# A change to a kernel

A Trainium2 kernel in raw Bass. Each change is traced through the code before it is run; then its result is given, and at the end why.

## The inputs

From the reference program:

~~~python
kernel_name = 'mk_conv_preact_d4_conv_nchw8_r4_adc212'
~~~

The reference program's inputs, by name, type and shape:

~~~text
x: float32 [2, 8, 256, 256]
L0_conv_w1: float32 [8, 256, 1024]
L0_conv_b1: float32 [8, 1024]
L0_conv_w2: float32 [8, 1024, 256]
L0_conv_b2: float32 [8, 256]
L1_conv_weight: float32 [8, 8, 3, 3]
L1_conv_bias: float32 [8]
L2_conv_w1: float32 [8, 256, 1024]
L2_conv_b1: float32 [8, 1024]
L2_conv_w2: float32 [8, 1024, 256]
L2_conv_b2: float32 [8, 256]
L3_conv_w1: float32 [8, 256, 1024]
L3_conv_b1: float32 [8, 1024]
L3_conv_w2: float32 [8, 1024, 256]
L3_conv_b2: float32 [8, 256]
~~~

## The kernel

This version passes the check below.

~~~python
from contextlib import ExitStack
import concourse.bass as bass
import concourse.mybir as mybir
F32 = mybir.dt.float32
F32R = mybir.dt.float32r
ALU = mybir.AluOpType
ACT = mybir.ActivationFunctionType
AX = mybir.AxisListType
B, C, N, D, H = 2, 8, 256, 256, 1024
PART = 128
DC = D // PART
NC = N // PART
TOK = B * N
HT = H // PART
NPAIR = C // 2
LAYERS = 3
EXPERTS = LAYERS * C
BCOLS = C * HT + C * DC
GN_EPS = 1e-5
RING = 4
KS = 3
ROWS = PART // C
OUTR = ROWS - (KS - 1)
NBLK = -(-D // OUTR)
LASTROW = D + 2 - ROWS
NP = N + 2
TILES = -(-NBLK // 2)
CRING = 3
DP = D + 2
BOTH = tuple(range(B))
CROSSED = (C - 2, C - 1, C, C + 1)
PASSES = ([(E, BOTH) for E in range(C - 2)]
          + [(E, (b,)) for pair in (CROSSED[0:2], CROSSED[2:4]) for b in range(B) for E in pair]
          + [(E, BOTH) for E in range(C + 2, EXPERTS)])
UNITS = HT * len(PASSES)
def pass_of(E, b):
    return next(p for p, (e, bs) in enumerate(PASSES) if e == E and b in bs)
def first_pass(E):
    return pass_of(E, 0)
def last_pass(E):
    return pass_of(E, B - 1)
def unit(p, t):
    return HT * p + t
def halved(p):
    return len(PASSES[p][1]) == 1
def width(p):
    return N * len(PASSES[p][1])
SPLITS = [(p, b) for p, (E, bs) in enumerate(PASSES) for b in bs]
def split_no(p, b):
    return SPLITS.index((p, b))
def evicted_by(p):
    return DC * (p + 1)
P6, P7, P8, P9, P10, P11, P12, P13 = (pass_of(E, b) for pair in (CROSSED[0:2], CROSSED[2:4])
                                      for b in range(B) for E in pair)
def split_steps():
    at = {}
    for p, b in SPLITS[2:]:
        if p in (P6, P7):
            at[unit(p - 1, 2)] = (p, b)
        elif p == P8:
            at[unit(P6, 5)] = (p, b)
        elif p == P9:
            at[unit(P7, 5)] = (p, b)
        elif p == P11:
            at[unit(P10, 4)] = (p, b)
        elif p == P13:
            at[unit(P12, 4)] = (p, b)
        elif p not in (P10, P12):
            at[unit(p - 1, 2 + 2 * b)] = (p, b)
    return at
def weight_steps():
    at = {}
    for E in range(1, EXPERTS):
        p = first_pass(E) - 1
        steps = [unit(p, t) for t in range(HT)]
        if E == C:
            steps = [unit(P9, t) for t in (4, 5, 6, 7)] + [unit(P10, t) for t in (0, 1, 2, 3)]
        elif E == C + 1:
            steps = [unit(P10, t) for t in (4, 5, 6, 7)] + [unit(P11, t) for t in (1, 3, 5, 7)]
        for k, u in enumerate(steps):
            at.setdefault(u, []).append((E, k))
    return at
SPLIT_AT = split_steps()
WEIGHTS_AT = weight_steps()
EARLY = 6
CONV_AT = {unit(P8, 7): (0,), unit(P9, 0): (1, 2, 3), unit(P9, 1): (4, 5), unit(P9, 3): (6, 7, 8), unit(P9, 4): (9,),
           unit(P10, 7): (10,), unit(P11, 0): (11, 12, 13), unit(P11, 1): (14, 15), unit(P11, 3): (16, 17, 18),
           unit(P11, 4): (19,)}
FIRST_TILES = {min(u for u in CONV_AT if CONV_AT[u][0] // TILES == b) - 1: b * TILES for b in range(B)}
def usual(p):
    return dict(sums=unit(p, 0), aggregate=unit(p, 1), mean=unit(p, 3), variance=unit(p, 5), eps=unit(p, 6),
                scale=unit(p, 7))
JOBS = [
    (0, BOTH, -1, {}),
    (2, BOTH, -1, dict(sums=4, aggregate=5, mean=7, variance=8, eps=8, scale=9)),
    (4, BOTH, -1, usual(2)),
    (0, BOTH, 0, usual(3)),
    (6, BOTH, -1, usual(4)),
    (2, BOTH, 0, usual(5)),
    (4, BOTH, 0, usual(P7)),
    (6, (0,), 0, dict(early=unit(P7, 6), sums=unit(P8, 2), aggregate=unit(P8, 2), mean=unit(P8, 3),
                      variance=unit(P8, 4), eps=unit(P8, 5), scale=unit(P8, 5))),
    (0, (0,), 0.5, dict(sums=unit(P9, 7), aggregate=unit(P9, 7), mean=unit(P9, 7), variance=unit(P9, 7),
                        eps=unit(P9, 7), scale=unit(P9, 7))),
    (6, (1,), 0, dict(early=unit(P10, 0), sums=unit(P10, 2), aggregate=unit(P10, 2), mean=unit(P10, 3),
                      variance=unit(P10, 4), eps=unit(P10, 5), scale=unit(P10, 5))),
    (0, (1,), 0.5, dict(sums=unit(P11, 7), aggregate=unit(P11, 7), mean=unit(P11, 7), variance=unit(P11, 7),
                        eps=unit(P11, 7), scale=unit(P11, 7))),
    (2, BOTH, 0.5, usual(P12)),
    (4, BOTH, 0.5, usual(pass_of(10, 0))),
    (6, BOTH, 0.5, usual(pass_of(12, 0))),
    (0, BOTH, 1, usual(pass_of(14, 0))),
    (2, BOTH, 1, usual(pass_of(16, 0))),
    (4, BOTH, 1, usual(pass_of(18, 0))),
    (6, BOTH, 1, usual(pass_of(20, 0))),
]
NJOBS = len(JOBS)
CONV_JOBS = {b: [J for J, (e, bs, of, _) in enumerate(JOBS) if of == 0 and b in bs] for b in range(B)}
LAST_CONV_JOB = {b: max(CONV_JOBS[b]) for b in range(B)}
def jobs_at(stage, u):
    return [J for J, job in enumerate(JOBS) if job[3].get(stage) == u]
def job_of(E, b):
    f, e = divmod(E, C)
    of = (-1, 0.5, 1)[f]
    return next(J for J, job in enumerate(JOBS) if job[2] == of and job[0] == e - e % 2 and b in job[1])
def weighed(J):
    return sum(len(job[1]) for job in JOBS[:J])
def rows_back(k):
    d, end = OUTR * k, min(OUTR * (k + 1), D)
    j = d - LASTROW + 1 if k == NBLK - 1 else 1
    parts = []
    while d < end:
        c = d // PART
        n = min(end, (c + 1) * PART) - d
        parts.append((j, n, c, d % PART))
        d, j = d + n, j + n
    return parts
PIECES_BACK = sum(len(rows_back(k)) for k in range(NBLK))
def blocks(q):
    b, i = divmod(q, TILES)
    return b, slice(2 * i, min(2 * i + 2, NBLK))
def tile_width(q):
    b, own = blocks(q)
    return own.stop - own.start
def build(nc, x, w1, b1, w2, b2, cw, cb, out):
    x1_dram = nc.dram_tensor("x1_scratch", (C, DP, TOK), F32, kind="Internal").ap()
    with ExitStack() as ctx:
        def sb(name, shape, dt=F32, where=ctx):
            return where.enter_context(nc.sbuf_tensor(name, shape, dt))
        def bank(name):
            return ctx.enter_context(nc.psum_tensor(name, [PART, 512], F32))
        def sem(name):
            return ctx.enter_context(nc.semaphore(name))
        XT = sb("XT", [PART, DC, B, C, N])
        W1raw = sb("W1raw", [PART, DC, H])
        W2raw = sb("W2raw", [PART, HT, D])
        W1h = sb("W1h", [PART, 2, DC, H], F32R)
        W1l = sb("W1l", [PART, 2, DC, H], F32R)
        W2h = sb("W2h", [PART, 2, HT, D], F32R)
        W2l = sb("W2l", [PART, 2, HT, D], F32R)
        Xh = sb("Xh", [PART, 2, DC, B, N], F32R)
        with ExitStack() as use:
            XN = sb("XN", [PART, 2, DC, B, N], F32, use)
        Xl = sb("Xl", [PART, 2, DC, B, N], F32R)
        ident = sb("ident", [PART, PART])
        ones_mean = sb("ones_mean", [PART, PART])
        half = sb("half", [PART, B])
        gelu_table = sb("gelu_table", [PART, B])
        bias_rows = sb("bias_rows", [BCOLS, LAYERS, PART])
        BT = sb("BT", [PART, LAYERS * BCOLS])
        BN = sb("BN", [PART, 2, B, 2, 6])
        MV = sb("MV", [PART, B, 2])
        MEAN = sb("MEAN", [PART, B])
        DM = sb("DM", [PART, B])
        Q = sb("Q", [PART, B])
        VE = sb("VE", [PART, B])
        RS = sb("RS", [PART, B])
        ST = sb("ST", [PART, NJOBS, 2 * B])
        CST = sb("CST", [PART, 2 * B])
        conv_rep = sb("conv_rep", [PART, C, KS * KS])
        conv_out = sb("conv_out", [PART, C * KS * KS])
        member = sb("member", [PART, NPAIR, 2, ROWS])
        group = sb("group", [PART, NPAIR])
        of_group = sb("of_group", [PART, NPAIR, 2])
        conv_bias = sb("conv_bias", [PART, 1])
        conv_mean = sb("conv_mean", [PART, 1])
        conv_abs = sb("conv_abs", [PART, C * KS * KS])
        conv_sum = sb("conv_sum", [PART, 1])
        conv_neg = sb("conv_neg", [PART, C, KS * KS])
        conv_sign = sb("conv_sign", [PART, C, KS * KS])
        diag = sb("diag", [PART, KS, C, ROWS])
        mask = sb("mask", [PART, KS, ROWS])
        band_tap = sb("band_tap", [PART, KS, ROWS, C])
        band_sum = sb("band_sum", [PART, ROWS, C])
        BAND = sb("BAND", [PART, KS, ROWS, C], F32R)
        with ExitStack() as use:
            CN = sb("CN", [PART, CRING, 2, NP], F32, use)
        Cl = sb("Cl", [PART, CRING, 2, NP], F32R)
        Ch = sb("Ch", [PART, CRING, 2, NP], F32R)
        with ExitStack() as use:
            NAT = sb("NAT", [PART, NPAIR, B, 2, NC, D], F32, use)
        with ExitStack() as use:
            XFIN = sb("XFIN", [PART, 2, DC, B, N], F32, use)
            OUTT = sb("OUTT", [PART, B, NC, D], F32, use)
        XC = sb("XC", [PART, B, NBLK, NP])
        with ExitStack() as use:
            HR = sb("HR", [PART, RING, TOK], F32, use)
        Hl = sb("Hl", [PART, RING, TOK], F32R)
        Hh = sb("Hh", [PART, RING, TOK], F32R)
        G1 = [bank(f"G1_{i}") for i in range(2)]
        ACC = [[bank(f"ACC_{i}_{m}") for m in range(DC)] for i in range(2)]
        STAT = bank("STAT")
        TR = bank("TR")
        ROT = [ACC[1][0], ACC[1][1], ACC[0][0], ACC[0][1]]
        x_first = [sem(f"x_first{i}") for i in range(2 * B)]
        x_in = [sem(f"x_in{g}") for g in range(1, NPAIR)]
        w1_in, w2_in, bias_in, conv_in = sem("w1_in"), sem("w2_in"), sem("bias_in"), sem("conv_in")
        consts, diag_zero = sem("consts"), sem("diag_zero")
        in_tr, in_evac_act, in_evac_dve = sem("in_tr"), sem("in_evac_act"), sem("in_evac_dve")
        bias_tr, bias_t = sem("bias_tr"), sem("bias_t")
        bn_done, mv_done, mean_mm, dm_done = sem("bn_done"), sem("mv_done"), sem("mean_mm"), sem("dm_done")
        q_done, var_mm, ve_done, rs_done, st_done = (sem("q_done"), sem("var_mm"), sem("ve_done"), sem("rs_done"),
                                                     sem("st_done"))
        whi, wlo = sem("whi"), sem("wlo")
        xn_done, xhi, xlo = sem("xn_done"), sem("xhi"), sem("xlo")
        g1_done, gelu_done, hhi, hlo, g2_done = (sem("g1_done"), sem("gelu_done"), sem("hhi"), sem("hlo"),
                                                 sem("g2_done"))
        evicted = sem("evicted")
        prep = sem("prep")
        x1_out, xc_in = sem("x1_out"), sem("xc_in")
        x1_last = [[sem(f"x1_last{e}{b}") for b in range(B)] for e in range(2)]
        xc_last = [sem(f"xc_last{b}") for b in range(B)]
        cst_done, pads = sem("cst_done"), sem("pads")
        cn_done, chi, clo, conv_mm, cbiased, cadded = (sem("cn_done"), sem("chi"), sem("clo"), sem("conv_mm"),
                                                       sem("cbiased"), sem("cadded"))
        x2_in = [sem(f"x2_in{b}") for b in range(B)]
        out_tr, out_evac = sem("out_tr"), sem("out_evac")
        out_st = [sem(f"out_st{b}") for b in range(B)]
        block = ctx.enter_context(nc.Block())
        def wait(eng, s, value):
            if value > 0:
                eng.wait_ge(s, value)
        def acc(p, m):
            return ACC[p % 2][m][:, 0:width(p)]
        def conv_bank(q):
            return (ACC[1 if q % TILES < EARLY else 0] + [TR])[q % TILES % CRING]
        def bank_of(i):
            return ROT[i] if i < 4 else ROT[i % 2] if i < 8 else TR
        def evacuated(i):
            return (in_evac_dve, i // 2 - 2) if i % 2 == 0 else (in_evac_act, i // 2 + 3)
        def same_slot(p):
            E, bs = PASSES[p]
            return [pass_of(E - 2, b) for b in bs] if E >= 2 else []
        @block.sync
        def _(sp):
            def load_x(g):
                for b in range(B):
                    sp.dma_start(NAT[:, g, b], x[b, 2 * g:2 * g + 2].rearrange("e (c p) d -> p e c d", p=PART)
                                 ).then_inc(x_in[g - 1], 16)
            def load_w1(E):
                f, e = divmod(E, C)
                wait(sp, wlo, 8 * E - 4)
                sp.dma_start(W1raw[:], w1[f][e].rearrange("(c p) h -> p c h", p=PART)).then_inc(w1_in, 16)
            def load_w2(E):
                f, e = divmod(E, C)
                wait(sp, wlo, 8 * E)
                sp.dma_start(W2raw[:], w2[f][e].rearrange("(t p) d -> p t d", p=PART)).then_inc(w2_in, 16)
            for i in range(2 * B):
                e, b = divmod(i, B)
                sp.dma_start(NAT[:, 0, b, e], x[b, e].rearrange("(c p) d -> p c d", p=PART)).then_inc(x_first[i], 16)
            load_w1(0)
            for f in range(LAYERS):
                sp.dma_start(bias_rows[0:C * HT, f, :], b1[f].rearrange("e (t p) -> (e t) p", p=PART)
                             ).then_inc(bias_in, 16)
                sp.dma_start(bias_rows[C * HT:BCOLS, f, :], b2[f].rearrange("e (c p) -> (e c) p", p=PART)
                             ).then_inc(bias_in, 16)
            load_w2(0)
            load_x(1)
            load_w1(1)
            for i in range(C):
                sp.dma_start(conv_rep[i:PART:C], cw[:, i].rearrange("o a b -> o (a b)").unsqueeze(0)
                             .broadcast_to([ROWS, C, KS * KS])).then_inc(conv_in, 16)
            sp.dma_start(conv_out[:], cw.rearrange("o i a b -> o (i a b)").unsqueeze(0)
                         .broadcast_to([ROWS, C, C * KS * KS])).then_inc(conv_in, 16)
            sp.dma_start(conv_bias[:], cb.unsqueeze(0).unsqueeze(2).broadcast_to([ROWS, C, 1])
                         ).then_inc(conv_in, 16)
            load_x(2)
            load_w2(1)
            load_x(3)
            def store_x1(e, bs, done):
                sp.wait_ge(evicted, evicted_by(pass_of(e, bs[-1])))
                cols = slice(bs[0] * N, (bs[-1] + 1) * N)
                rows = x1_dram[e, :, cols].rearrange("r (b n) -> r b n", n=N)
                for i, b in enumerate(bs):
                    sp.dma_start(rows[1:D + 1, i].rearrange("(c p) n -> p c n", p=PART), XT[:, :, b, e]
                                 ).then_inc(done, 16)
                sp.dma_start(rows[0:1], XT[0:1, 0, bs[0]:bs[-1] + 1, e]).then_inc(done, 16)
                sp.dma_start(rows[D + 1:DP], XT[PART - 1:PART, DC - 1, bs[0]:bs[-1] + 1, e]).then_inc(done, 16)
            def load_xc(e, bs, stored, value, done):
                if e == 0:
                    sp.wait_ge(in_tr, B * C)
                sp.wait_ge(stored, value)
                all_rows = slice(e, PART, C)
                written, further = slice(e, OUTR * C, C), slice(OUTR * C + e, PART, C)
                last = NBLK - 1
                for b in bs:
                    rows = x1_dram[e, :, b * N:(b + 1) * N]
                    sp.dma_start(XC[written, b, 0:last, 1:N + 1],
                                 rows[0:OUTR * last].rearrange("(k j) n -> j k n", j=OUTR)).then_inc(done, 16)
                    sp.dma_start(XC[further, b, 0:last - 1, 1:N + 1],
                                 rows[OUTR:OUTR * last].rearrange("(k j) n -> j k n", j=OUTR)[0:KS - 1]
                                 ).then_inc(done, 16)
                    sp.dma_start(XC[further, b, last - 1, 1:N + 1], rows[OUTR * last:OUTR * last + KS - 1]
                                 ).then_inc(done, 16)
                    sp.dma_start(XC[all_rows, b, last, 1:N + 1], rows[LASTROW:DP]).then_inc(done, 16)
            def give_back(q):
                b, own = blocks(q)
                sp.wait_ge(cadded, q + 1)
                for k in range(own.start, own.stop):
                    for j, n, c, p0 in rows_back(k):
                        sp.dma_start(XT[p0:p0 + n, c, b].rearrange("p o n -> p (o n)"),
                                     XC[j * C:(j + n) * C, b, k, 1:N + 1]).then_inc(x2_in[b], 16)
            for E in range(2, C + 1):
                if E >= 3:
                    store_x1(E - 3, BOTH, x1_out)
                load_w1(E)
                if E >= 3:
                    load_xc(E - 3, BOTH, x1_out, 64 * (E - 2), xc_in)
                load_w2(E)
            for e in (C - 2, C - 1):
                store_x1(e, (0,), x1_last[e - C + 2][0])
                load_xc(e, (0,), x1_last[e - C + 2][0], 48, xc_last[0])
            for q in range(TILES):
                give_back(q)
            store_x1(C - 2, (1,), x1_last[0][1])
            load_xc(C - 2, (1,), x1_last[0][1], 48, xc_last[1])
            load_w1(C + 1)
            store_x1(C - 1, (1,), x1_last[1][1])
            load_xc(C - 1, (1,), x1_last[1][1], 48, xc_last[1])
            load_w2(C + 1)
            for q in range(TILES, B * TILES):
                give_back(q)
            for E in range(C + 2, 2 * C):
                load_w1(E)
                load_w2(E)
            def store_out(e, b, n):
                sp.wait_ge(out_evac, 2 * n - 1 + b)
                sp.dma_start(out[b, e].rearrange("(c p) d -> p c d", p=PART), OUTT[:, b]).then_inc(out_st[b], 16)
            for e in range(C):
                load_w1(2 * C + e)
                if e >= 3:
                    store_out(e - 3, 0, e - 2)
                load_w2(2 * C + e)
                if e >= 3:
                    store_out(e - 3, 1, e - 2)
            for e in range(C - 3, C):
                for b in range(B):
                    store_out(e, b, e + 1)
            for b in range(B):
                sp.wait_ge(out_st[b], 16 * C)
        @block.gpsimd
        def _(pool):
            nc.gpsimd.memset(ident[:], 0.0).then_inc(diag_zero, 1)
            nc.gpsimd.memset(ones_mean[:], 1.0 / PART).then_inc(consts, 1)
            nc.gpsimd.memset(half[:], -0.5).then_inc(consts, 1)
            nc.gpsimd.memset(diag[:], 0.0).then_inc(diag_zero, 1)
            nc.gpsimd.memset(member[:], 0.0).then_inc(diag_zero, 1)
            pool.wait_ge(diag_zero, 1)
            nc.gpsimd.affine_select(out=ident[:], in_=ident[:], compare_op=ALU.not_equal, fill=1.0, base=0,
                                    pattern=[[-1, PART]], channel_multiplier=1).then_inc(consts, 1)
            pool.wait_ge(diag_zero, 3)
            for kw in range(KS):
                nc.gpsimd.affine_select(out=diag[:, kw], in_=diag[:, kw], compare_op=ALU.not_equal, fill=1.0,
                                        base=C * (1 - kw), pattern=[[-1, C], [-C, ROWS]], channel_multiplier=1
                                        ).then_inc(consts, 1)
            nc.gpsimd.affine_select(out=member[:], in_=member[:], compare_op=ALU.not_equal, fill=1.0, base=0,
                                    pattern=[[-2, NPAIR], [-1, 2], [-C, ROWS]], channel_multiplier=1
                                    ).then_inc(consts, 1)
            def rstd(J):
                bs = JOBS[J][1]
                own = slice(bs[0], bs[-1] + 1)
                pool.wait_ge(ve_done, J + 1)
                nc.gpsimd.tensor_tensor(RS[:, own], VE[:, own], half[:, own], ALU.pow).then_inc(rs_done, 1)
            def double_edges(b):
                pool.wait_ge(xc_in, 16 * 8 * (C - 2))
                pool.wait_ge(xc_last[b], 16 * 8)
                nc.gpsimd.tensor_copy(XC[:, b, :, 0:1], XC[:, b, :, 1:2]).then_inc(pads, 1)
                nc.gpsimd.tensor_copy(XC[:, b, :, NP - 1:NP], XC[:, b, :, N:N + 1]).then_inc(pads, 1)
                pool.wait_ge(pads, 2 + 2 * b)
            def normalise_tile(q):
                b, own = blocks(q)
                wait(pool, conv_mm, q - CRING + 1)
                nc.gpsimd.tensor_scalar(CN[:, q % CRING, 0:tile_width(q)], XC[:, b, own], CST[:, b:b + 1],
                                        CST[:, B + b:B + b + 1], ALU.mult, ALU.add).then_inc(cn_done, 1)
            for J in range(NJOBS):
                rstd(J)
                for b in range(B):
                    if J == LAST_CONV_JOB[b]:
                        double_edges(b)
                        pool.wait_ge(cst_done, 2 + 2 * b)
                        for q in range(b * TILES, (b + 1) * TILES):
                            normalise_tile(q)
        @block.scalar
        def _(act):
            def x_evac(i):
                e, b = divmod(i, B)
                act.wait_ge(in_tr, i + 1)
                if i < 4:
                    act.wait_ge(bn_done, i + 1)
                src = bank_of(i)
                nc.scalar.activation(XT[:, :, b, e], src[:].rearrange("p (c n) -> p c n", c=DC), ACT.Copy
                                     ).then_inc(in_evac_act, 1)
            def w_hi(E, k):
                par, free = E % 2, HT * (last_pass(E - 2) + 1) if E >= 2 else 0
                if k < 4:
                    act.wait_ge(w1_in, 16 * (E + 1))
                    wait(act, g1_done, free)
                    c, hh = divmod(k, 2)
                    at = slice(hh * 512, hh * 512 + 512)
                    dst, src = W1h[:, par, c, at], W1raw[:, c, at]
                else:
                    act.wait_ge(w2_in, 16 * (E + 1))
                    wait(act, g2_done, free)
                    at = slice(2 * (k - 4), 2 * (k - 4) + 2)
                    dst, src = W2h[:, par, at], W2raw[:, at]
                nc.scalar.activation(dst, src, ACT.Copy).then_inc(whi, 1)
            def x_hi(p, b):
                par = PASSES[p][0] % 2
                act.wait_ge(xn_done, split_no(p, b) + 1)
                nc.scalar.activation(Xh[:, par, :, b], XN[:, par, :, b], ACT.Copy).then_inc(xhi, 1)
            def gelu(u):
                p, t = divmod(u, HT)
                E, n = PASSES[p][0], width(p)
                f, e = divmod(E, C)
                act.wait_ge(g1_done, u + 1)
                wait(act, g2_done, u - RING + 1)
                act_of_layer = ACT.Gelu if f == LAYERS - 1 else ACT.Gelu_apprx_tanh
                col = BCOLS * f + HT * e + t
                nc.scalar.activation(HR[:, u % RING, 0:n], G1[u % 2][:, 0:n], act_of_layer,
                                     bias=BT[:, col:col + 1]).then_inc(gelu_done, 1)
                act.wait_ge(gelu_done, u + 1)
                nc.scalar.activation(Hh[:, u % RING, 0:n], HR[:, u % RING, 0:n], ACT.Copy
                                     ).then_inc(hhi, 1)
            def conv_high(q):
                b, own = blocks(q)
                w = tile_width(q)
                if q == 0:
                    act.wait_ge(prep, 5 + KS)
                act.wait_ge(cn_done, q + 1)
                nc.scalar.activation(Ch[:, q % CRING, 0:w], CN[:, q % CRING, 0:w], ACT.Copy
                                     ).then_inc(chi, 1)
                at = XC[:, b, own, 1:N + 1]
                nc.scalar.activation(at, at, ACT.Identity, bias=conv_bias[:, 0:1]).then_inc(cbiased, 1)
            def out_evac_step(E, b, src=TR):
                n = E - 2 * C
                act.wait_ge(out_tr, 2 * n + b + 1)
                wait(act, out_st[b], 16 * n)
                nc.scalar.activation(OUTT[:, b].rearrange("p c d -> p (c d)"), src[:], ACT.Copy
                                     ).then_inc(out_evac, 1)
            act.wait_ge(consts, 2)
            nc.scalar.activation(gelu_table[:], half[:], ACT.Gelu_apprx_tanh)
            for i in range(4):
                x_evac(i)
            for k in range(4):
                w_hi(0, k)
            for b in range(B):
                x_hi(0, b)
            for k in range(4, 8):
                w_hi(0, k)
            act.wait_ge(bias_t, 1)
            for u in range(UNITS):
                p, t = divmod(u, HT)
                E = PASSES[p][0]
                tiles = CONV_AT.get(u, ())
                ahead = [q for q in range(tiles[0] + 2, tiles[-1] + 3) if q // TILES == tiles[0] // TILES] if tiles else []
                for q in ahead[0:1]:
                    conv_high(q)
                gelu(u)
                for q in ahead[1:]:
                    conv_high(q)
                if u in FIRST_TILES:
                    for q in (FIRST_TILES[u], FIRST_TILES[u] + 1):
                        conv_high(q)
                if E == 0 and t in (0, 2):
                    x_evac(4 + t)
                for weight in WEIGHTS_AT.get(u, ()):
                    w_hi(*weight)
                if u in SPLIT_AT:
                    x_hi(*SPLIT_AT[u])
                if u == unit(P9, 7):
                    x_hi(P10, 0)
                if u == unit(P11, 7):
                    x_hi(P12, 1)
                if E == 1 and t % 2 == 0:
                    x_evac(8 + t)
                if E > 2 * C and t in (5, 7):
                    out_evac_step(E - 1, (t - 5) // 2)
            for b in range(B):
                out_evac_step(EXPERTS - 1, b, (TR, G1[0])[b])
        @block.vector
        def _(dve):
            def x_evac(i):
                e, b = divmod(i, B)
                dve.wait_ge(in_tr, i + 1)
                nc.vector.tensor_copy(XT[:, :, b, e], bank_of(i)[:].rearrange("p (c n) -> p c n", c=DC)
                                      ).then_inc(in_evac_dve, 1)
            def sums(J, channels=(0, 1)):
                e, bs, of, steps = JOBS[J]
                for b in bs:
                    for i in channels:
                        if of == 0:
                            dve.wait_ge(evicted, evicted_by(pass_of(e + i, b)))
                        elif of == 0.5:
                            dve.wait_ge(x2_in[b], 16 * PIECES_BACK)
                        elif of == 1:
                            dve.wait_ge(evicted, evicted_by(pass_of(C + e + i, b)))
                        nc.vector.bn_stats(BN[:, J % 2, b, i], XT[:, :, b, e + i]).then_inc(bn_done, 1)
            def aggregate(J):
                bs = JOBS[J][1]
                dve.wait_ge(bn_done, 2 * (weighed(J) + len(bs)))
                for b in bs:
                    nc.vector.bn_aggr(MV[:, b], BN[:, J % 2, b].rearrange("p i s -> p (i s)")).then_inc(mv_done, 1)
            def deviate(J):
                bs = JOBS[J][1]
                own = slice(bs[0], bs[-1] + 1)
                dve.wait_ge(mean_mm, J + 1)
                nc.vector.tensor_copy(MEAN[:, own], STAT[:, own])
                nc.vector.tensor_tensor(DM[:, own], MV[:, own, 0], STAT[:, own], ALU.subtract).then_inc(dm_done, 1)
                dve.wait_ge(dm_done, J + 1)
                for b in bs:
                    nc.vector.scalar_tensor_tensor(Q[:, b:b + 1], DM[:, b:b + 1], DM[:, b:b + 1], MV[:, b, 1:2],
                                                   ALU.mult, ALU.add).then_inc(q_done, 1)
            def add_eps(J):
                bs = JOBS[J][1]
                dve.wait_ge(var_mm, J + 1)
                nc.vector.tensor_scalar(VE[:, bs[0]:bs[-1] + 1], STAT[:, B + bs[0]:B + bs[-1] + 1], GN_EPS, None,
                                        ALU.add).then_inc(ve_done, 1)
            def scale_shift(J):
                bs = JOBS[J][1]
                own = slice(bs[0], bs[-1] + 1)
                dve.wait_ge(rs_done, J + 1)
                nc.vector.tensor_copy(ST[:, J, own], RS[:, own])
                nc.vector.scalar_tensor_tensor(ST[:, J, B + bs[0]:B + bs[-1] + 1], MEAN[:, own], -1.0, RS[:, own],
                                               ALU.mult, ALU.mult).then_inc(st_done, 1)
            def w_lo(E, k):
                par = E % 2
                dve.wait_ge(whi, 8 * E + k + 1)
                if k < 4:
                    c, hh = divmod(k, 2)
                    at = slice(hh * 512, hh * 512 + 512)
                    dst, src, high = W1l[:, par, c, at], W1raw[:, c, at], W1h[:, par, c, at]
                else:
                    at = slice(2 * (k - 4), 2 * (k - 4) + 2)
                    dst, src, high = W2l[:, par, at], W2raw[:, at], W2h[:, par, at]
                nc.vector.tensor_tensor(dst, src, high.bitcast(F32), ALU.subtract).then_inc(wlo, 1)
            def norm(p, b):
                E = PASSES[p][0]
                par, J = E % 2, job_of(E, b)
                dve.wait_ge(st_done, J + 1)
                if E >= 2:
                    dve.wait_ge(g1_done, HT * (pass_of(E - 2, b) + 1))
                nc.vector.tensor_scalar(XN[:, par, :, b], XT[:, :, b, E % C], ST[:, J, b:b + 1],
                                        ST[:, J, B + b:B + b + 1], ALU.mult, ALU.add).then_inc(xn_done, 1)
            def x_lo(p, b):
                par = PASSES[p][0] % 2
                dve.wait_ge(xhi, split_no(p, b) + 1)
                nc.vector.tensor_tensor(Xl[:, par, :, b], XN[:, par, :, b],
                                        Xh[:, par, :, b].bitcast(F32), ALU.subtract).then_inc(xlo, 1)
            def h_lo(u):
                n = width(u // HT)
                dve.wait_ge(hhi, u + 1)
                nc.vector.tensor_tensor(Hl[:, u % RING, 0:n], HR[:, u % RING, 0:n],
                                        Hh[:, u % RING, 0:n].bitcast(F32), ALU.subtract).then_inc(hlo, 1)
            def evict(p, bs=None):
                E, bs = PASSES[p][0], bs or PASSES[p][1]
                f, e = divmod(E, C)
                dve.wait_ge(g2_done, HT * (p + 1))
                if f == LAYERS - 1:
                    wait(dve, out_tr, 2 * (E - 2 * C) - 2)
                own = slice(bs[0], bs[-1] + 1)
                cols = slice(0, width(p)) if len(bs) == len(PASSES[p][1]) else slice(bs[0] * N, (bs[-1] + 1) * N)
                for m in range(DC):
                    at = XT[:, m, own, e]
                    dst = XFIN[:, E % 2, m, own] if f == LAYERS - 1 else at
                    col = BCOLS * f + C * HT + DC * e + m
                    nc.vector.scalar_tensor_tensor(dst, acc(p, m)[:, cols].rearrange("p (b n) -> p b n", n=N),
                                                   BT[:, col:col + 1], at, ALU.add, ALU.add).then_inc(evicted, 1)
            def to_partitions(b):
                dve.wait_ge(st_done, LAST_CONV_JOB[b] + 1)
                for g, J in enumerate(CONV_JOBS[b]):
                    nc.vector.tensor_scalar(of_group[:, g, :], ST[:, J, b:2 * B:B], group[:, g:g + 1], None, ALU.mult
                                            ).then_inc(cst_done, 1) if g == NPAIR - 1 else (
                        nc.vector.tensor_scalar(of_group[:, g, :], ST[:, J, b:2 * B:B], group[:, g:g + 1], None,
                                                ALU.mult))
                dve.wait_ge(cst_done, 2 * b + 1)
                nc.vector.tensor_reduce(CST[:, b:2 * B:B], of_group[:].rearrange("p g s -> p s g"), AX.X, ALU.add
                                        ).then_inc(cst_done, 1)
            def signs_and_means():
                dve.wait_ge(conv_in, 16 * (C + 2))
                dve.wait_ge(consts, 4 + KS)
                nc.vector.tensor_scalar(conv_neg[:], conv_rep[:], 0.0, None, ALU.is_lt).then_inc(prep, 1)
                nc.vector.scalar_tensor_tensor(conv_abs[:], conv_out[:], -1.0, conv_out[:], ALU.mult, ALU.max,
                                               accum_out=conv_sum[:]).then_inc(prep, 1)
                for kw in range(KS):
                    nc.vector.tensor_reduce(mask[:, kw], diag[:, kw].rearrange("p c j -> p j c"), AX.X, ALU.add
                                            ).then_inc(prep, 1)
                nc.vector.tensor_reduce(group[:], member[:].rearrange("p g i j -> p g (i j)"), AX.X, ALU.add
                                        ).then_inc(prep, 1)
                dve.wait_ge(prep, 3 + KS)
                nc.vector.scalar_tensor_tensor(conv_sign[:], conv_rep[:], 0.0, conv_neg[:], ALU.is_gt, ALU.subtract
                                               ).then_inc(prep, 1)
                nc.vector.tensor_scalar(conv_mean[:], conv_sum[:], 1.0 / (C * KS * KS), None, ALU.mult
                                        ).then_inc(prep, 1)
            def band(kh):
                before = 5 + KS + kh * (KS + 2)
                dve.wait_ge(prep, before)
                sign = conv_sign[:].rearrange("p o (a b) -> p a b o", a=KS)
                for kw in range(KS):
                    nc.vector.tensor_tensor(band_tap[:, kw],
                                            sign[:, kh, kw:kw + 1].broadcast_to([PART, ROWS, C]),
                                            mask[:, kw].unsqueeze(2).broadcast_to([PART, ROWS, C]), ALU.mult
                                            ).then_inc(prep, 1)
                dve.wait_ge(prep, before + KS)
                nc.vector.tensor_tensor(band_sum[:], band_tap[:, 0], band_tap[:, 1], ALU.add).then_inc(prep, 1)
                dve.wait_ge(prep, before + KS + 1)
                nc.vector.tensor_tensor(BAND[:, kh], band_sum[:], band_tap[:, 2], ALU.add).then_inc(prep, 1)
            def conv_low(q):
                w = tile_width(q)
                dve.wait_ge(chi, q + 1)
                nc.vector.tensor_tensor(Cl[:, q % CRING, 0:w], CN[:, q % CRING, 0:w],
                                        Ch[:, q % CRING, 0:w].bitcast(F32), ALU.subtract).then_inc(clo, 1)
            def conv_add(q):
                b, own = blocks(q)
                w = tile_width(q)
                dve.wait_ge(cbiased, q + 1)
                dve.wait_ge(conv_mm, q + 1)
                at = XC[:, b, own, 1:N + 1]
                nc.vector.scalar_tensor_tensor(at, conv_bank(q)[:, 0:w * N].rearrange("p (k n) -> p k n", k=w),
                                               conv_mean[:, 0:1], at, ALU.mult, ALU.add).then_inc(cadded, 1)
            for i in range(4):
                e, b = divmod(i, B)
                dve.wait_ge(in_tr, i + 1)
                nc.vector.bn_stats(BN[:, 0, b, e], ROT[i][:]).then_inc(bn_done, 1)
            aggregate(0)
            deviate(0)
            w_lo(0, 0)
            add_eps(0)
            w_lo(0, 1)
            scale_shift(0)
            dve.wait_ge(in_evac_act, B * 2)
            for b in range(B):
                norm(0, b)
            for b in range(B):
                w_lo(0, 2 + b)
                x_lo(0, b)
            dve.wait_ge(bias_tr, LAYERS)
            nc.vector.tensor_copy(BT[:], TR[:, 0:LAYERS * BCOLS]).then_inc(bias_t, 1)
            for k in range(4, 8):
                w_lo(0, k)
            dve.wait_ge(bias_t, 1)
            for u in range(UNITS):
                p, t = divmod(u, HT)
                E = PASSES[p][0]
                for J in jobs_at("aggregate", u):
                    if JOBS[J][3]["sums"] != u:
                        aggregate(J)
                if t == 2 and p > 0:
                    evict(p - 1)
                for J in jobs_at("sums", u):
                    if "early" in JOBS[J][3]:
                        sums(J, (1,))
                        aggregate(J)
                tiles = CONV_AT.get(u, ())
                if u - 1 in CONV_AT:
                    conv_add(CONV_AT[u - 1][-1])
                if tiles and tiles[0] % TILES < TILES - 1:
                    conv_low(tiles[0] + 1)
                h_lo(u)
                for q in tiles[1:]:
                    conv_add(q - 1)
                    if (q + 1) % TILES:
                        conv_low(q + 1)
                if E == 0 and t in (1, 3):
                    x_evac(4 + t)
                for weight in WEIGHTS_AT.get(u, ()):
                    w_lo(*weight)
                for J in range(NJOBS):
                    e, bs, of, steps = JOBS[J]
                    if steps.get("early") == u:
                        sums(J, (0,))
                    if steps.get("sums") == u and "early" not in steps:
                        if u == 4:
                            for i in (7, 8):
                                dve.wait_ge(*evacuated(i))
                        sums(J)
                        if steps["aggregate"] == u:
                            aggregate(J)
                    if steps.get("mean") == u:
                        deviate(J)
                    if steps.get("eps") == u:
                        add_eps(J)
                    if steps.get("scale") == u:
                        scale_shift(J)
                        for b in range(B):
                            if J == LAST_CONV_JOB[b]:
                                to_partitions(b)
                if u + 1 in SPLIT_AT:
                    norm(*SPLIT_AT[u + 1])
                if u in SPLIT_AT:
                    x_lo(*SPLIT_AT[u])
                if u in FIRST_TILES:
                    conv_low(FIRST_TILES[u])
                if u == unit(P9, 7):
                    norm(P10, 0)
                    x_lo(P10, 0)
                if u == unit(P11, 7):
                    norm(P12, 1)
                    x_lo(P12, 1)
                if E == 1 and t % 2 == 1:
                    x_evac(8 + t)
                if E == 1 and t == 6:
                    signs_and_means()
                if u == HT:
                    for i in (B * C - 1, B * C):
                        pass
                if E == 2 and t in (2, 4, 6):
                    band(t // 2 - 1)
            for b in range(B):
                evict(len(PASSES) - 1, (b,))
        @block.tensor
        def _(pe):
            def x_transpose(i):
                e, b = divmod(i, B)
                if i < 2 * B:
                    pe.wait_ge(x_first[i], 16)
                elif i % (2 * B) == 0:
                    pe.wait_ge(x_in[e // 2 - 1], 32)
                if i in (6, 7):
                    pe.wait_ge(*evacuated(i - 1))
                if i == 8:
                    pe.wait_ge(bias_t, 1)
                if i > 8:
                    pe.wait_ge(*evacuated(i))
                dst = bank_of(i)
                for c in range(DC):
                    for r in range(NC):
                        at = c * N + r * PART
                        ins = nc.tensor.transpose(dst[:, at:at + PART],
                                                  NAT[:, e // 2, b, e % 2, r, c * PART:(c + 1) * PART], ident[:])
                ins.then_inc(in_tr, 1)
            def stay_busy(n):
                for _ in range(n):
                    nc.tensor.matmul(G1[1][:, 0:PART], ident[:], ones_mean[:], start=True, stop=True)
            def mean_over_partitions(J):
                bs = JOBS[J][1]
                pe.wait_ge(mv_done, weighed(J) + len(bs))
                wait(pe, ve_done, J)
                nc.tensor.matmul(STAT[:, bs[0]:bs[-1] + 1], ones_mean[:], MV[:, bs[0]:bs[-1] + 1, 0], start=True,
                                 stop=True).then_inc(mean_mm, 1)
            def variance_over_partitions(J):
                bs = JOBS[J][1]
                pe.wait_ge(q_done, weighed(J) + len(bs))
                nc.tensor.matmul(STAT[:, B + bs[0]:B + bs[-1] + 1], ones_mean[:], Q[:, bs[0]:bs[-1] + 1], start=True,
                                 stop=True).then_inc(var_mm, 1)
            def g1(u):
                p, t = divmod(u, HT)
                E, bs = PASSES[p]
                par, n = E % 2, width(p)
                wait(pe, gelu_done, u - 1)
                if t == 0:
                    pe.wait_ge(xlo, split_no(p, bs[-1]) + 1)
                    pe.wait_ge(wlo, 8 * E + 4)
                col = slice(t * PART, (t + 1) * PART)
                parts = [(w, xx, c) for c in range(DC) for w, xx in ((W1l, Xh), (W1h, Xl), (W1h, Xh))]
                for i, (w, xx, c) in enumerate(parts):
                    rhs = xx[:, par, c, bs[0]:bs[-1] + 1].rearrange("p b n -> p (b n)")
                    ins = nc.tensor.matmul(G1[u % 2][:, 0:n], w[:, par, c, col], rhs,
                                           start=i == 0, stop=i == len(parts) - 1)
                ins.then_inc(g1_done, 1)
            def g2(u):
                p, t = divmod(u, HT)
                E, par, n = PASSES[p][0], PASSES[p][0] % 2, width(p)
                pe.wait_ge(hhi, u + 1)
                if t % 2 == 0:
                    pe.wait_ge(wlo, 8 * E + 5 + t // 2)
                if t == 0:
                    wait(pe, evicted, evicted_by(p - 2))
                    if p in (P9, P10, P11, P12):
                        pe.wait_ge(cadded, TILES * ((p - P9) // 2) + (EARLY if p in (P9, P11) else TILES))
                high, low = Hh[:, u % RING, 0:n], Hl[:, u % RING, 0:n]
                for m in range(DC):
                    col = slice(m * PART, (m + 1) * PART)
                    nc.tensor.matmul(acc(p, m), W2l[:, par, t, col], high, start=t == 0, stop=False)
                    nc.tensor.matmul(acc(p, m), W2h[:, par, t, col], high, start=False, stop=False)
                pe.wait_ge(hlo, u + 1)
                for m in range(DC):
                    col = slice(m * PART, (m + 1) * PART)
                    ins = nc.tensor.matmul(acc(p, m), W2h[:, par, t, col], low, start=False, stop=t == HT - 1)
                ins.then_inc(g2_done, 1)
            def conv_tile(q):
                w = tile_width(q)
                if q == 0:
                    pe.wait_ge(prep, 5 + KS + KS * (KS + 2))
                pe.wait_ge(chi, q + 1)
                wait(pe, cadded, q - CRING + 1)
                pe.wait_ge(evicted, evicted_by((P7 if q < TILES else P9) + (0 if q % TILES < EARLY else 1)))
                parts = [(xx, kh) for xx in (Ch, Cl) for kh in range(KS)]
                for i, (xx, kh) in enumerate(parts):
                    if i == KS:
                        pe.wait_ge(clo, q + 1)
                    ins = nc.tensor.matmul(conv_bank(q)[:, 0:w * N].rearrange("p (k n) -> p k n", k=w),
                                           BAND[:, kh].rearrange("p j o -> p (j o)"),
                                           xx[:, q % CRING, 0:w, kh:kh + N], start=i == 0, stop=i == len(parts) - 1)
                ins.then_inc(conv_mm, 1)
            def out_transpose(E, b, dst=TR):
                n = E - 2 * C
                pe.wait_ge(evicted, evicted_by(len(PASSES) - EXPERTS + E) + (b * DC if E == EXPERTS - 1 else 0))
                if dst is TR:
                    wait(pe, out_evac, 2 * n + b)
                for r in range(NC):
                    for c in range(DC):
                        at = r * D + c * PART
                        ins = nc.tensor.transpose(dst[:, at:at + PART], XFIN[:, E % 2, c, b, r * PART:(r + 1) * PART],
                                                  ident[:])
                ins.then_inc(out_tr, 1)
            pe.wait_ge(consts, 3)
            stay_busy(5)
            for i in range(4):
                x_transpose(i)
            stay_busy(5)
            mean_over_partitions(0)
            stay_busy(3)
            variance_over_partitions(0)
            pe.wait_ge(bias_in, 16 * 2 * LAYERS)
            for f in range(LAYERS):
                nc.tensor.transpose(TR[:, f * BCOLS:(f + 1) * BCOLS], bias_rows[:, f, :], ident[0:BCOLS, 0:BCOLS]
                                    ).then_inc(bias_tr, 1)
            stay_busy(16)
            for u in range(UNITS):
                p, t = divmod(u, HT)
                E = PASSES[p][0]
                waits_for_conv = p in (P10, P12)
                tiles = CONV_AT.get(u, ())
                if waits_for_conv and t == 0:
                    g2(u - 2)
                    g2(u - 1)
                g1(u)
                for q in tiles[0:1]:
                    conv_tile(q)
                if u >= 2 and not (waits_for_conv and t < 2):
                    g2(u - 2)
                for q in tiles[1:]:
                    conv_tile(q)
                for J in jobs_at("mean", u):
                    mean_over_partitions(J)
                for J in jobs_at("variance", u):
                    variance_over_partitions(J)
                if E == 0 and t < 4:
                    x_transpose(4 + t)
                if E == 1:
                    x_transpose(8 + t)
                if E > 2 * C and t in (4, 6):
                    out_transpose(E - 1, t // 2 - 2)
            for u in (UNITS - 2, UNITS - 1):
                g2(u)
            for b in range(B):
                out_transpose(EXPERTS - 1, b, (TR, G1[0])[b])
_INS = {"x": (B, C, N, D)}
for _l in ("L0", "L2", "L3"):
    _INS.update({f"{_l}_conv_w1": (C, D, H), f"{_l}_conv_b1": (C, H), f"{_l}_conv_w2": (C, H, D),
                 f"{_l}_conv_b2": (C, D)})
_INS.update({"L1_conv_weight": (C, C, KS, KS), "L1_conv_bias": (C,)})
def kernel(**inputs):
    import numpy as np
    import concourse.bacc as bacc
    from concourse.bass_utils import run_bass_kernel_spmd
    nc = bacc.Bacc("TRN2", target_bir_lowering=False, num_devices=1)
    arrays, t = {}, {}
    for name, shape in _INS.items():
        arrays[f"in_{name}"] = np.ascontiguousarray(inputs[name])
        t[name] = nc.dram_tensor(f"in_{name}", shape, F32, kind="ExternalInput").ap()
    out = nc.dram_tensor("out_x", (B, C, N, D), F32, kind="ExternalOutput").ap()
    layers = ("L0", "L2", "L3")
    build(nc, t["x"], *([t[f"{name}_conv_{p}"] for name in layers] for p in ("w1", "b1", "w2", "b2")),
          t["L1_conv_weight"], t["L1_conv_bias"], out)
    r = run_bass_kernel_spmd(nc, [arrays], core_ids=[0])
    return r.results[0]["out_x"]
~~~

## The check

Each version is built for the chip and then run in the instruction-level simulator with its race detector on. The run must end, and the outputs must be finite and agree with the reference within bounds. A version can fail by a data race, a semaphore race, a deadlock, NaN or inf, wrong values, a read of memory that it has not written, or a refusal by the build. The simulator fills memory that was never written with NaN and refuses most reads of bytes that still belong to an earlier tile.

## Change 1, to the kernel above

~~~diff
--- before.py
+++ after.py
@@ -82,10 +82,10 @@
     return at
 SPLIT_AT = split_steps()
 WEIGHTS_AT = weight_steps()
-EARLY = 6
+EARLY = (6, TILES)
 CONV_AT = {unit(P8, 7): (0,), unit(P9, 0): (1, 2, 3), unit(P9, 1): (4, 5), unit(P9, 3): (6, 7, 8), unit(P9, 4): (9,),
-           unit(P10, 7): (10,), unit(P11, 0): (11, 12, 13), unit(P11, 1): (14, 15), unit(P11, 3): (16, 17, 18),
-           unit(P11, 4): (19,)}
+           unit(P10, 4): (10,), unit(P10, 5): (11, 12), unit(P10, 6): (13,), unit(P10, 7): (14, 15),
+           unit(P11, 0): (16, 17), unit(P11, 1): (18, 19)}
 FIRST_TILES = {min(u for u in CONV_AT if CONV_AT[u][0] // TILES == b) - 1: b * TILES for b in range(B)}
 def usual(p):
     return dict(sums=unit(p, 0), aggregate=unit(p, 1), mean=unit(p, 3), variance=unit(p, 5), eps=unit(p, 6),
@@ -102,8 +102,8 @@
                       variance=unit(P8, 4), eps=unit(P8, 5), scale=unit(P8, 5))),
     (0, (0,), 0.5, dict(sums=unit(P9, 7), aggregate=unit(P9, 7), mean=unit(P9, 7), variance=unit(P9, 7),
                         eps=unit(P9, 7), scale=unit(P9, 7))),
-    (6, (1,), 0, dict(early=unit(P10, 0), sums=unit(P10, 2), aggregate=unit(P10, 2), mean=unit(P10, 3),
-                      variance=unit(P10, 4), eps=unit(P10, 5), scale=unit(P10, 5))),
+    (6, (1,), 0, dict(sums=unit(P10, 0), aggregate=unit(P10, 0), mean=unit(P10, 1), variance=unit(P10, 2),
+                      eps=unit(P10, 2), scale=unit(P10, 2))),
     (0, (1,), 0.5, dict(sums=unit(P11, 7), aggregate=unit(P11, 7), mean=unit(P11, 7), variance=unit(P11, 7),
                         eps=unit(P11, 7), scale=unit(P11, 7))),
     (2, BOTH, 0.5, usual(P12)),
@@ -243,7 +243,7 @@
         def acc(p, m):
             return ACC[p % 2][m][:, 0:width(p)]
         def conv_bank(q):
-            return (ACC[1 if q % TILES < EARLY else 0] + [TR])[q % TILES % CRING]
+            return (ACC[1 if q % TILES < EARLY[q // TILES] else 0] + [TR])[q % TILES % CRING]
         def bank_of(i):
             return ROT[i] if i < 4 else ROT[i % 2] if i < 8 else TR
         def evacuated(i):
@@ -664,15 +664,15 @@
                 for J in jobs_at("aggregate", u):
                     if JOBS[J][3]["sums"] != u:
                         aggregate(J)
-                if t == 2 and p > 0:
+                if u - 1 in CONV_AT:
+                    conv_add(CONV_AT[u - 1][-1])
+                if t == 2 and p > 0 and p not in (P10, P12):
                     evict(p - 1)
                 for J in jobs_at("sums", u):
                     if "early" in JOBS[J][3]:
                         sums(J, (1,))
                         aggregate(J)
                 tiles = CONV_AT.get(u, ())
-                if u - 1 in CONV_AT:
-                    conv_add(CONV_AT[u - 1][-1])
                 if tiles and tiles[0] % TILES < TILES - 1:
                     conv_low(tiles[0] + 1)
                 h_lo(u)
@@ -682,6 +682,8 @@
                         conv_low(q + 1)
                 if E == 0 and t in (1, 3):
                     x_evac(4 + t)
+                if u in (unit(P9, 7), unit(P11, 7)):
+                    evict(p)
                 for weight in WEIGHTS_AT.get(u, ()):
                     w_lo(*weight)
                 for J in range(NJOBS):
@@ -720,9 +722,6 @@
                     x_evac(8 + t)
                 if E == 1 and t == 6:
                     signs_and_means()
-                if u == HT:
-                    for i in (B * C - 1, B * C):
-                        pass
                 if E == 2 and t in (2, 4, 6):
                     band(t // 2 - 1)
             for b in range(B):
@@ -786,7 +785,7 @@
                 if t == 0:
                     wait(pe, evicted, evicted_by(p - 2))
                     if p in (P9, P10, P11, P12):
-                        pe.wait_ge(cadded, TILES * ((p - P9) // 2) + (EARLY if p in (P9, P11) else TILES))
+                        pe.wait_ge(cadded, TILES * ((p - P9) // 2) + (EARLY[(p - P9) // 2] if p in (P9, P11) else TILES))
                 high, low = Hh[:, u % RING, 0:n], Hl[:, u % RING, 0:n]
                 for m in range(DC):
                     col = slice(m * PART, (m + 1) * PART)
@@ -803,7 +802,7 @@
                     pe.wait_ge(prep, 5 + KS + KS * (KS + 2))
                 pe.wait_ge(chi, q + 1)
                 wait(pe, cadded, q - CRING + 1)
-                pe.wait_ge(evicted, evicted_by((P7 if q < TILES else P9) + (0 if q % TILES < EARLY else 1)))
+                pe.wait_ge(evicted, evicted_by((P7 if q < TILES else P9) + (0 if q % TILES < EARLY[q // TILES] else 1)))
                 parts = [(xx, kh) for xx in (Ch, Cl) for kh in range(KS)]
                 for i, (xx, kh) in enumerate(parts):
                     if i == KS:
@@ -844,6 +843,9 @@
                 if waits_for_conv and t == 0:
                     g2(u - 2)
                     g2(u - 1)
+                    for J in jobs_at("mean", u - 1):
+                        mean_over_partitions(J)
+                        variance_over_partitions(J)
                 g1(u)
                 for q in tiles[0:1]:
                     conv_tile(q)
@@ -851,10 +853,11 @@
                     g2(u - 2)
                 for q in tiles[1:]:
                     conv_tile(q)
-                for J in jobs_at("mean", u):
-                    mean_over_partitions(J)
-                for J in jobs_at("variance", u):
-                    variance_over_partitions(J)
+                if u not in (unit(P9, 7), unit(P11, 7)):
+                    for J in jobs_at("mean", u):
+                        mean_over_partitions(J)
+                    for J in jobs_at("variance", u):
+                        variance_over_partitions(J)
                 if E == 0 and t < 4:
                     x_transpose(4 + t)
                 if E == 1:
~~~

### Trace

1. Hunks, in order.
 - `EARLY = (6, TILES)`; `CONV_AT` for b=1 moves to units (P10,4)..(P11,1). This touches the conv schedule on PE, ACT and DVE, and through `FIRST_TILES` the first-tile unit.
 - Job 9 `(6,(1,),0)` loses `early`. Sums and aggregate move to (P10,0), mean to (P10,1), variance, eps and scale to (P10,2). This touches BN, MV, STAT, ST.
 - `conv_bank` indexes `EARLY[q // TILES]`: banks ACC[1], ACC[0], TR.
 - DVE: `conv_add` of the previous unit's last tile moves ahead of `evict`; `evict(p-1)` is skipped for P10 and P12.
 - DVE: `evict(p)` is added at (P9,7) and (P11,7), before the `w_lo` loop (`g2_done`, `evicted`, XT, ACC).
 - A dead `pass` loop is removed.
 - PE: `cadded` wait in `g2` and `evicted` wait in `conv_tile` use the new EARLY.
 - PE: mean and variance of units 79 and 95 move after the two `g2` calls at t=0 of P10 and P12.

2. Numbers. C=8, HT=8, OUTR=14, NBLK=19, TILES=10, DC=2. Passes 0..5 are E0..5; P6..P13 are 6..13 with (E6,b0),(E7,b0),(E6,b1),(E7,b1),(E8,b0),(E9,b0),(E8,b1),(E9,b1). Unit (P9,7)=79, (P10,0)=80, (P11,0)=88, (P11,7)=95, (P12,0)=96. `evicted_by(9)`=20. First-tile unit for b=1 is 83.

3. Banks for the b=1 tiles. Do tiles 10..19 in ACC[1] and TR collide with accumulators? P10 uses ACC[0]. `conv_tile` waits `evicted` 20, so P9 has left ACC[1]. P11, also in ACC[1], waits at t=0 for `cadded` 10+10=20. P10 waits 10, P9 waits 6. A slot's reuse waits `cadded` q-2, so tile 13 waits for 11, meaning tile 10 was added. Closed by these waits.

4. Can tiles 10..19 run in the new units?
 - u=83: ACT makes `conv_high(10)`, `(11)`; DVE `conv_low(10)`. The pool needs `cst_done` 4, given by `to_partitions(1)` at u=82.
 - u=85: PE `conv_tile(11)`, `g2(83)`, `conv_tile(12)`; DVE `conv_add(10)`, `conv_low(12)`, `h_lo(85)`, `conv_add(11)`, `conv_low(13)`. Tile 12 needs `clo` 13 and `cadded` 10, both available.
 - u=87: tile 15 needs `cadded` 13 from `conv_add(12)` at DVE u=86 and `clo` 16 from u=87 before `h_lo(87)`.
 - u=89: tiles 18, 19 need `chi` 20 from ACT at u=88; `normalise_tile(19)` waits `conv_mm` 17, given by tile 16 at PE u=88.
 - u=90: DVE does `conv_add(19)` before `evict(10)`; PE `g2(88)` waits `cadded` 20. No cycle.

5. Job 9 at P10. `sums(9)` at u=80 waits `evicted` 18 and 20. `evict(9)` now runs at u=79, so 20 is reached. PE mean at u=81, variance at u=82 after `g2(80)`; DVE `add_eps` and `scale_shift` at u=82 then get `var_mm` 10 and `rs_done` 10. STAT is rewritten only after `ve_done` 9. XC for b=1 needs SP: `load_w1(9)` waits `wlo` 68, reached at the end of u=79's `w_lo`. Closed.

6. New `evict(9)` at u=79: does it wait on something DVE does later? It waits `g2_done` 80, so `g2(78)` and `g2(79)`, which PE runs at the start of u=80. They need `hhi`/`hlo` 80; `h_lo(79)` precedes the evict on DVE. Their `wlo` need is E7's: t=6 waits 8*7+5+3=64. E7's weights are split at pass `first_pass(7)-1`=6, so `wlo` is already past 64. The `w_lo(8,3)` that follows the evict is not needed by E7. PE then runs mean and variance of job 8, matching DVE's `sums(8)`, `deviate(8)`. No cycle here.

7. New `evict(11)` at u=95, same question. It waits `dve.wait_ge(g2_done, HT * (p + 1))` = 96, so `g2(94)` and `g2(95)` must finish. PE runs both at the start of u=96. `g2(94)` is P11, t=6, E=9: `if t % 2 == 0: pe.wait_ge(wlo, 8 * E + 5 + t // 2)` gives 72+5+3 = 80.

8. Who brings `wlo` to 80? Each `w_lo` adds 1: E0..E8 give 72, and E9's eight pieces give 73..80. `weight_steps` for `E == C + 1` is `[unit(P10, t) for t in (4, 5, 6, 7)] + [unit(P11, t) for t in (1, 3, 5, 7)]`, so pieces k=4..7 fall at units 89, 91, 93 and 95. Piece k=7 is at u=95 itself. E10's pieces start in pass 13, later still. No other line increments `wlo`.

9. Order on DVE within u=95: `h_lo(95)`, then
 `if u in (unit(P9, 7), unit(P11, 7)): evict(p)`
 and only then `for weight in WEIGHTS_AT.get(u, ()): w_lo(*weight)`.
 When DVE stands at the evict, `wlo` is 79. The Trainium skill's PSUM page states that the VectorE queue is strict FIFO, so `w_lo(9,7)` cannot pass the wait in front of it.

10. The cycle: DVE waits `g2_done` 96; `g2_done` stands at 94 at most, as PE is held before `g2(94)` by `wlo` 80; `wlo` 80 comes from DVE's `w_lo(9,7)`, behind the evict. ACT cannot break it: `w_hi(9,7)` raises only `whi`. Before the change, the evict of P11 stood at P12 t=2, after that `w_lo`, which is why the same weight placement ran.

11. Remaining places. The moved `conv_add(5)` at u=74 precedes `evict(8)`; it needs `conv_mm` 6 from PE u=73, so no wait is inverted. Give-back into XT b=1 follows `cadded`, behind `evict(9)` and the channel loads into XC. PE's postponed mean of job 10 would come after `g2(95)`, never reached.

12. Weighing: banks, tile counts and the first early evict hold. The second early evict closes a DVE–PE cycle on every schedule, with no timing dependence and no earlier race found. The forecast is a deadlock in unit 95.

Verdict before the run: it deadlocks (chance of passing: 2 in 100).

### Result

The version deadlocked.

~~~text
DeadlockException: Deadlock detected!
simulate(): machine quiescent with 50 timeline(s) still parked — deadlock:
  core 0 I-1323: parked on SemWait { wait: SyncWait { sync_type: semaphore, id: 129, ant_name: Some("xn_done"), wait_mode: sem_ge_imm, wait_value: Some(19), wait_reg: None }, receive_overhead_ns: 8 }
  core 0 I-300: parked on SemWait { wait: SyncWait { sync_type: semaphore, id: 128, ant_name: Some("wlo"), wait_mode: sem_ge_imm, wait_value: Some(80), wait_reg: None }, receive_overhead_ns: 0 }
  core 0 I-3233: parked on SemWait { wait: SyncWait { sync_type: semaphore, id: 136, ant_name: Some("g2_done"), wait_mode: sem_ge_imm, wait_value: Some(96), wait_reg: None }, receive_overhead_ns: 7 }
[cut]
~~~

## Why change 1 failed

Another version passed the same check. Against the failing version:

~~~diff
--- before.py
+++ after.py
@@ -682,10 +682,10 @@
                         conv_low(q + 1)
                 if E == 0 and t in (1, 3):
                     x_evac(4 + t)
+                for weight in WEIGHTS_AT.get(u, ()):
+                    w_lo(*weight)
                 if u in (unit(P9, 7), unit(P11, 7)):
                     evict(p)
-                for weight in WEIGHTS_AT.get(u, ()):
-                    w_lo(*weight)
                 for J in range(NJOBS):
                     e, bs, of, steps = JOBS[J]
                     if steps.get("early") == u:
~~~

Each part waits for the other.

At unit 95, `unit(P11, 7)`, the changed vector stream runs `evict(p)` with p = 11 before `w_lo(*weight)`. The evict waits `g2_done` for `HT * (p + 1)` = 96. That is I-3233, whose message prints exactly this value.

`g2_done` can reach 96 only after `g2(94)` and `g2(95)`. At t = 6 with E = 9, `g2(94)` waits `wlo` for `8 * E + 5 + t // 2` = 80. I-300 prints this semaphore and value, but the sync stream's `load_w2(10)` waits for `wlo` 80 too, and a number so far below those of the scalar and vector waits suggests that I-300 is that one; the tensor engine's own wait would then be in the cut part of the message.

E0 to E8 supply 72 increments, and E9 pieces k = 0..6 bring the count to 79. The last piece, k = 7, is placed at unit 95, on the vector queue behind the evict. The skill's PSUM page calls that queue strict FIFO. I-1323, `xn_done` 19, is likely ACT's `x_hi(P12, 1)`: `norm(P12, 1)` also stands behind the evict.

The repair's only hunk puts the `w_lo` loop before `evict(p)`. `w_lo(9,7)` needs only `whi` 80, so `wlo` reaches 80 and the matmuls finish. This removes the cycle and silences nothing.

A chip should hang too (not run): the waits are in the code, and the skill's hang page lists unsatisfiable semaphore waits as a cause.

The trace in hindsight. The forecast was right, and by the real cause. Steps 7 to 9 decided it: `g2(94)` needs `wlo` 80, the eighth E9 piece falls at unit 95, and `evict(p)` stands before `w_lo` on the same queue. The printed waits, 96 and 80, match its numbers. Step 6, which cleared unit 79, recounts correctly: E7 needs only `wlo` 64. The passing version keeps the tile schedule, bank choice and early job 9 of steps 3 to 5, so its pass closes those doubts for the simulator. No step rested on left-out lines.

To carry over. When a wait on a later result is moved earlier in an in-order engine's stream, list the increments that stream still issues after it, and check whether the awaited engine needs any of them, at every unit where the moved call is placed.
